# Folding the attention layer norm into centred projection weights, with x loaded already transposed and the start-up schedule rewritten as one table

A Trainium2 kernel in Tile, reviewed for correctness before it was run.

## The reference

~~~python
import numpy as np
import jax
import jax.numpy as jnp
def _softmax(x, axis=-1):
    return jax.nn.softmax(x, axis=axis)
def _gelu(x):
    return jax.nn.gelu(x, approximate=True)
def _silu(x):
    return jax.nn.silu(x)
def _sigmoid(x):
    return jax.nn.sigmoid(x)
def _layernorm(x, axis=-1, eps=1e-05):
    m = jnp.mean(x, axis=axis, keepdims=True)
    v = jnp.var(x, axis=axis, keepdims=True)
    return (x - m) / jnp.sqrt(v + eps)
def _scatter_add(tgt, idx, src, axis=0):
    return tgt.at[idx].add(src)
def _segment_sum(src, seg, n):
    return jax.ops.segment_sum(src, seg, n)
kernel_name = 'mk_seq_preln_d1_jaxref_r8_788ef5'
def setup_inputs(seed: int=0):
    np.random.seed(seed)
    _w = jnp.asarray
    def _L0_attn_setup():
        import jax, jax.numpy as jnp
        import numpy as np
        DIM = 256
        N_HEADS = 16
        HEAD_DIM = DIM // N_HEADS
        WINDOW = 32
        B, S = (2, 256)
        key = jax.random.key(seed)
        kx, kq, kk, kv, ko = jax.random.split(key, 5)
        bound = 1.0 / np.sqrt(DIM)
        x = jax.random.normal(kx, (B, S, DIM), dtype=jnp.float32)
        wq = jax.random.uniform(kq, (DIM, DIM), jnp.float32, -bound, bound)
        wk = jax.random.uniform(kk, (DIM, DIM), jnp.float32, -bound, bound)
        wv = jax.random.uniform(kv, (DIM, DIM), jnp.float32, -bound, bound)
        wo = jax.random.uniform(ko, (DIM, DIM), jnp.float32, -bound, bound)
        return {'x': x, 'wq': wq, 'wk': wk, 'wv': wv, 'wo': wo}
    _L0_attn_in = _L0_attn_setup()
    def _L0_ffn_setup():
        import jax, jax.numpy as jnp
        import numpy as np
        HIDDEN = 256
        INTER = 1024
        COMPRESSION = 128.9
        def _n_ctrl(out_size, in_size):
            return max(16, int(out_size * in_size / COMPRESSION))
        def _catmull_rom_grid(n_ctrl, n_samples):
            t = np.linspace(0.0, n_ctrl - 1.0, n_samples, dtype=np.float64)
            i = np.clip(np.floor(t).astype(np.int64), 0, n_ctrl - 2)
            f = (t - i).astype(np.float32)
            idx = np.stack([np.clip(i + k, 0, n_ctrl - 1) for k in (-1, 0, 1, 2)], axis=0)
            return (jnp.asarray(idx.astype(np.int32)), jnp.asarray(f))
        def spline_reconstruct(control_points, out_size, in_size):
            n = out_size * in_size
            idx, f = _catmull_rom_grid(control_points.shape[0], n)
            p0, p1, p2, p3 = (control_points[idx[0]], control_points[idx[1]], control_points[idx[2]], control_points[idx[3]])
            f2 = f * f
            f3 = f2 * f
            w = 0.5 * (2.0 * p1 + (p2 - p0) * f + (2.0 * p0 - 5.0 * p1 + 4.0 * p2 - p3) * f2 + (3.0 * p1 - p0 - 3.0 * p2 + p3) * f3)
            return w.reshape(out_size, in_size)
        key = jax.random.key(seed)
        k0, k1, k2, k3 = jax.random.split(key, 4)
        hidden_states = jax.random.normal(k0, (4, 256, HIDDEN), dtype=jnp.float32)
        gate_cp = jax.random.normal(k1, (_n_ctrl(INTER, HIDDEN),), dtype=jnp.float32) * 0.02
        up_cp = jax.random.normal(k2, (_n_ctrl(INTER, HIDDEN),), dtype=jnp.float32) * 0.02
        down_cp = jax.random.normal(k3, (_n_ctrl(HIDDEN, INTER),), dtype=jnp.float32) * 0.02
        return {'hidden_states': hidden_states, 'gate_cp': gate_cp, 'up_cp': up_cp, 'down_cp': down_cp}
    _L0_ffn_in = _L0_ffn_setup()
    _d = {'L0_attn_x': _L0_attn_in['x'], 'L0_attn_wq': _L0_attn_in['wq'], 'L0_attn_wk': _L0_attn_in['wk'], 'L0_attn_wv': _L0_attn_in['wv'], 'L0_attn_wo': _L0_attn_in['wo'], 'L0_ffn_gate_cp': _L0_ffn_in['gate_cp'], 'L0_ffn_up_cp': _L0_ffn_in['up_cp'], 'L0_ffn_down_cp': _L0_ffn_in['down_cp']}
    _x0 = _d['L0_attn_x']
    _d['L0_attn_x'] = jax.random.normal(jax.random.fold_in(jax.random.key(seed), 1), (16, 256, 256), dtype=_x0.dtype)
    del _x0
    return _d
def reference(L0_attn_x, L0_attn_wq, L0_attn_wk, L0_attn_wv, L0_attn_wo, L0_ffn_gate_cp, L0_ffn_up_cp, L0_ffn_down_cp):
    def _L0_attn_ref(x, wq, wk, wv, wo):
        import jax, jax.numpy as jnp
        import numpy as np
        DIM = 256
        N_HEADS = 16
        HEAD_DIM = DIM // N_HEADS
        WINDOW = 32
        B, S = (2, 256)
        b, s, d = x.shape
        scale = HEAD_DIM ** (-0.5)
        q = (x @ wq.T).reshape(b, s, N_HEADS, HEAD_DIM)
        k = (x @ wk.T).reshape(b, s, N_HEADS, HEAD_DIM)
        v = (x @ wv.T).reshape(b, s, N_HEADS, HEAD_DIM)
        scores = jnp.einsum('bihd,bjhd->bhij', q, k) * scale
        idx = jnp.arange(s)
        mask = idx[None, :] - idx[:, None] > WINDOW // 2
        scores = jnp.where(mask[None, None, :, :], -jnp.inf, scores)
        attn = jax.nn.softmax(scores, axis=-1)
        out = jnp.einsum('bhij,bjhd->bihd', attn, v).reshape(b, s, d)
        return out @ wo.T
    def _L0_ffn_ref(hidden_states, gate_cp, up_cp, down_cp):
        import jax, jax.numpy as jnp
        import numpy as np
        HIDDEN = 256
        INTER = 1024
        COMPRESSION = 128.9
        def _n_ctrl(out_size, in_size):
            return max(16, int(out_size * in_size / COMPRESSION))
        def _catmull_rom_grid(n_ctrl, n_samples):
            t = np.linspace(0.0, n_ctrl - 1.0, n_samples, dtype=np.float64)
            i = np.clip(np.floor(t).astype(np.int64), 0, n_ctrl - 2)
            f = (t - i).astype(np.float32)
            idx = np.stack([np.clip(i + k, 0, n_ctrl - 1) for k in (-1, 0, 1, 2)], axis=0)
            return (jnp.asarray(idx.astype(np.int32)), jnp.asarray(f))
        def spline_reconstruct(control_points, out_size, in_size):
            n = out_size * in_size
            idx, f = _catmull_rom_grid(control_points.shape[0], n)
            p0, p1, p2, p3 = (control_points[idx[0]], control_points[idx[1]], control_points[idx[2]], control_points[idx[3]])
            f2 = f * f
            f3 = f2 * f
            w = 0.5 * (2.0 * p1 + (p2 - p0) * f + (2.0 * p0 - 5.0 * p1 + 4.0 * p2 - p3) * f2 + (3.0 * p1 - p0 - 3.0 * p2 + p3) * f3)
            return w.reshape(out_size, in_size)
        gate_w = spline_reconstruct(gate_cp, INTER, HIDDEN)
        up_w = spline_reconstruct(up_cp, INTER, HIDDEN)
        down_w = spline_reconstruct(down_cp, HIDDEN, INTER)
        gate = jnp.einsum('bsh,ih->bsi', hidden_states, gate_w)
        up = jnp.einsum('bsh,ih->bsi', hidden_states, up_w)
        inter = jax.nn.silu(gate) * up
        return jnp.einsum('bsi,hi->bsh', inter, down_w)
    x = L0_attn_x
    x = x + _L0_attn_ref(_layernorm(x, axis=-1), L0_attn_wq, L0_attn_wk, L0_attn_wv, L0_attn_wo)
    x = x + _L0_ffn_ref(_layernorm(x, axis=-1), L0_ffn_gate_cp, L0_ffn_up_cp, L0_ffn_down_cp)
    return x
_drawn_inputs = setup_inputs
def setup_inputs(seed=0):
    import zlib
    import numpy as np
    out = dict(_drawn_inputs(seed))
    spreads = {}
    factors = {'L0_attn_wq': 4.059, 'L0_attn_wk': 3.93, 'L0_ffn_up_cp': 3.12, 'L0_ffn_down_cp': 3.291}
    for name, (base, spread) in spreads.items():
        noise = np.random.default_rng([zlib.crc32(name.encode()), seed]).standard_normal(out[name].shape)
        drawn = base * np.exp(spread * noise) if base else spread * noise
        out[name] = jnp.asarray(drawn.astype(out[name].dtype))
    for name, factor in factors.items():
        out[name] = (out[name] * factor).astype(out[name].dtype)
    return out
~~~

## The kernel before

This version passed the check below.

~~~python
from contextlib import ExitStack
from math import comb
import numpy as np
import concourse.bass as bass
import concourse.tile as tile
from concourse import mybir
from concourse.masks import make_identity
from concourse._compat import with_exitstack
F32 = mybir.dt.float32
BF16 = mybir.dt.bfloat16
AF = mybir.ActivationFunctionType
ALU = mybir.AluOpType
AX = mybir.AxisListType
PSUM = bass.MemoryType.PSUM
P = 128
B, S, DIM = 16, 256, 256
H, HD = 16, 16
G = 4
LOOK = 16
INTER = 1024
EPS = 1e-5
NEG = -1e30
NROW = 1024
N_CTRL = 2033
NPART = NROW // 2
JB = S + LOOK - P
HB = P // 2
I1 = P - LOOK
W1 = S - I1
M0 = P - LOOK
W0 = JB + HB + LOOK
def spline_tables():
    t = np.linspace(0.0, N_CTRL - 1.0, NROW * 256, dtype=np.float64)
    i = np.clip(np.floor(t).astype(np.int64), 0, N_CTRL - 2).reshape(NROW, 2, P)
    first = i[:, :, 0]
    second = i - first[:, :, None]
    assert second.min() == 0 and second.max() == 1
    step = (N_CTRL - 1.0) / (NROW * 256 - 1)
    mid = (256 * np.arange(NROW)[:, None] + P * np.arange(2) + 0.5 * (P - 1)) * step
    place, h = (np.arange(P) - 0.5 * (P - 1)) / HB, HB * step
    cubic = 0.5 * np.array(
        [[0, -1, 2, -1], [2, 0, -5, 3], [0, 1, 4, -3], [0, 0, -1, 1]], np.float64
    )
    tab = np.zeros((2, 2, 2, 4, 4, NPART + 2 * P))
    for kc in range(2):
        for piece in range(2):
            f = mid[:, kc] - first[:, kc] - piece
            for k in range(4):
                for p in range(4):
                    weight = sum(
                        cubic[k, n] * comb(n, p) * f ** (n - p) * h**p for n in range(p, 4)
                    )
                    for part in range(2):
                        to = tab[kc, piece, part, k, p]
                        to[0:NPART] = weight[NPART * part :][:NPART]
                        to[NPART + P * part :][:P] = place**p
    tab = tab.reshape(P, NPART + 2 * P).astype(np.float32)
    return first, second.transpose(2, 1, 0).astype(np.uint8), tab
class InOrder:
    def __init__(self, tc, engine):
        self.tc, self.engine = tc, engine
    def __getattr__(self, name):
        fn = getattr(self.engine, name)
        def call(*args, **kwargs):
            return self.tc.keep_in_program_order(fn(*args, **kwargs))
        return call
@with_exitstack
def block_kernel(
    ctx: ExitStack,
    tc: tile.TileContext,
    x: bass.AP,
    wqT: bass.AP,
    wkT: bass.AP,
    wvT: bass.AP,
    woT: bass.AP,
    cps: bass.AP,
    tab: bass.AP,
    second: bass.AP,
    out: bass.AP,
):
    nc = tc.nc
    pe, dve, act, pool, sp = (
        InOrder(tc, e) for e in (nc.tensor, nc.vector, nc.scalar, nc.gpsimd, nc.sync)
    )
    const = ctx.enter_context(tc.tile_pool(name="const", bufs=1))
    sb = ctx.enter_context(tc.tile_pool(name="sb", bufs=2))
    sb1 = ctx.enter_context(tc.tile_pool(name="sb1", bufs=1))
    sb4 = ctx.enter_context(tc.tile_pool(name="sb4", bufs=4))
    sb6 = ctx.enter_context(tc.tile_pool(name="sb6", bufs=6))
    sbx = ctx.enter_context(tc.tile_pool(name="sbx", bufs=10))
    dr = ctx.enter_context(tc.tile_pool(name="dr", bufs=2, space=bass.MemoryType.DRAM))
    ps_s = ctx.enter_context(tc.tile_pool(name="ps_s", bufs=1, space=PSUM))
    ps_f = ctx.enter_context(tc.tile_pool(name="ps_f", bufs=2, space=PSUM))
    ps_m = ctx.enter_context(tc.tile_pool(name="ps_m", bufs=2, space=PSUM))
    xs = {}
    def load_x(b, engine):
        xs[b] = sbx.tile([P, 2, DIM], F32, tag="x", name=f"x{b}")
        engine.dma_start(xs[b], x[b].rearrange("(c p) d -> p c d", p=P))
    AHEAD = 2
    load_x(0, sp)
    w_in = {}
    for nm, src in (("q", wqT), ("k", wkT), ("v", wvT), ("o", woT)):
        t = const.tile([P, 2, DIM], F32, tag=f"w{nm}", name=f"w{nm}")
        act.dma_start(t, src.rearrange("(kc p) o -> p kc o", p=P))
        w_in[nm] = t
    load_x(1, sp)
    tab_in = const.tile([P, NPART + 2 * P], F32, tag="tab", name="tab_in")
    sp.dma_start(tab_in, tab)
    cp_in = const.tile([P, 3, NPART], F32, tag="cp", name="cp_in")
    second_in = const.tile([P, 2, NROW], mybir.dt.uint8, tag="second", name="second_in")
    for w in range(3):
        sp.dma_start(cp_in[:, w, :], cps[w])
        if w == 0:
            load_x(2, sp)
            sp.dma_start(second_in, second)
    load_x(3, sp)
    ident = const.tile([P, P], F32, tag="ident", name="ident")
    make_identity(nc, ident)
    neghalf = const.tile([P, 2], F32, tag="neghalf", name="neghalf")
    pool.memset(neghalf, -0.5)
    mask0 = const.tile([P, JB], F32, tag="mask0", name="mask0")
    mask1 = const.tile([P, S], F32, tag="mask1", name="mask1")
    masks = (mask0, mask1)
    NQK = 3 + AHEAD
    qks = [
        const.tile([P, 2, G, S], F32, tag=f"qk{i}", name=f"qk{i}") for i in range(NQK)
    ]
    vs = [
        const.tile([P, 2, H, 32], F32, tag=f"v{i}", name=f"v{i}") for i in range(NQK)
    ]
    def scores_and_values(i):
        pool.memset(qks[i][:, 1], -1.0)
        pool.memset(vs[i], 0.0)
        pool.memset(vs[i][:, :, :, HD : HD + 1], 1.0)
    def constants():
        for t, n, first in ((mask0, JB, 0), (mask1, S, P)):
            pool.memset(t, 0.0)
            pool.affine_select(
                out=t, in_=t, compare_op=ALU.is_ge, fill=NEG, base=first + LOOK,
                pattern=[[-1, n]], channel_multiplier=1,
            )
    gateT = const.tile([P, 2, INTER], F32, tag="gateT", name="gateT")
    upT = const.tile([P, 2, INTER], F32, tag="upT", name="upT")
    downT = const.tile([P, 8, DIM], F32, tag="downT", name="downT")
    xns, xnTs, mxs, aus, aos, recs, x2s, x2Ts = ({} for _ in range(8))
    es, inters, qkcs = {}, {}, {}
    moments = {}
    def norm_stats(b, nm):
        stats = sb.tile([P, 2, 6], F32, tag=f"stats{nm}", name=f"stats{nm}{b}")
        mv = sb.tile([P, 2, 2], F32, tag=f"mv{nm}", name=f"mv{nm}{b}")
        for c in range(2):
            dve.bn_stats(stats[:, c, :], xs[b][:, c, :])
            dve.bn_aggr(mv[:, c, :], stats[:, c, :])
        rstd = sb.tile([P, 2], F32, tag=f"rstd{nm}", name=f"rstd{nm}{b}")
        dve.tensor_scalar_add(rstd, mv[:, :, 1], EPS)
        pool.tensor_tensor(rstd, rstd, neghalf, ALU.pow)
        moments[b, nm] = mv, rstd
    def normed(b, nm):
        mv, rstd = moments.pop((b, nm))
        xn = sb.tile([P, 2, DIM], F32, tag=f"xn{nm}", name=f"xn{nm}{b}")
        for c in range(2):
            dve.tensor_scalar(
                xn[:, c, :], xs[b][:, c, :], mv[:, c, 0:1], rstd[:, c : c + 1],
                ALU.subtract, ALU.mult,
            )
        return xn
    def transposed(src, dst, nm):
        pt = ps_m.tile([P, 2, S], F32, tag="m", name=f"p{nm}")
        for kc in range(2):
            for c in range(2):
                pe.transpose(
                    pt[:, kc, c * P : (c + 1) * P],
                    src[:, c, kc * P : (kc + 1) * P],
                    ident,
                )
        act.copy(dst, pt)
    def stats_a(b):
        norm_stats(b, "a")
    def norm_a(b):
        xns[b] = normed(b, "a")
    def turn_a(b):
        xnTs[b] = sb.tile([P, 2, S], F32, tag="xnT", name=f"xnT{b}")
        transposed(xns.pop(b), xnTs[b], f"ta{b}")
    def project_qk(b):
        qkcs[b] = qkc = sb.tile([P, 2, 2, S], F32, tag="qkc", name=f"qkc{b}")
        for i, nm in enumerate("qk"):
            pq = ps_m.tile([P, 2, S], F32, tag="m", name=f"p{nm}{b}")
            for oc in range(2):
                for kc in range(2):
                    pe.matmul(
                        pq[:, oc, :],
                        lhsT=w_in[nm][:, kc, oc * P : (oc + 1) * P],
                        rhs=xnTs[b][:, kc, :],
                        start=(kc == 0),
                        stop=(kc == 1),
                    )
            act.activation(
                qkc[:, i], pq, AF.Copy, scale=HD**-0.5 if nm == "q" else 1.0
            )
    def spread(b):
        qkc = qkcs.pop(b)
        for gg in range(2):
            for r in range(4):
                at = 64 * gg + 16 * r
                (act if b == 0 and r % 2 else sp).dma_start(
                    qks[b % NQK][32 * r : 32 * r + HD, :, gg::2, :], qkc[at : at + HD]
                )
    def project_v(b):
        pv = ps_m.tile([P, 2, DIM], F32, tag="m", name=f"pv{b}")
        for c in range(2):
            for kc in range(2):
                pe.matmul(
                    pv[:, c, :],
                    lhsT=xnTs[b][:, kc, c * P : (c + 1) * P],
                    rhs=w_in["v"][:, kc, :],
                    start=(kc == 0),
                    stop=(kc == 1),
                )
        for c in range(2):
            act.copy(
                vs[b % NQK][:, c, :, 0:HD],
                pv[:, c, :].rearrange("p (h d) -> p h d", d=HD),
            )
        del xnTs[b]
    tiles = [
        ps_s.tile([P, 2, 512], F32, tag=f"s{pr}", name=f"scores{pr}") for pr in range(2)
    ]
    def scores(qk, maxima, g, first, to, n):
        half = slice(first % P, first % P + HB)
        for r in range(4):
            q4 = slice(32 * r, 32 * r + HD + (0 if maxima else 1))
            on = 0 if maxima else 1
            pe.matmul(
                tiles[r // 2][half, r % 2, to : to + n],
                lhsT=qk[q4, on, g, first : first + HB],
                rhs=qk[q4, 1 - on, g, 0:n] if maxima else qk[q4, 0, g, S - n : S],
                start=True,
                stop=True,
            )
    def find_max(b, g, r, c, at, n):
        h = 4 * g + r
        seen = sb.tile([P, S], BF16, tag="seen", name=f"z{b}_{h}_{c}")
        dve.tensor_tensor_reduce(
            out=seen[:, 0:n],
            in0=tiles[r // 2][:, r % 2, at : at + n],
            in1=masks[c],
            scale=1.0,
            scalar=NEG,
            op0=ALU.add,
            op1=ALU.max,
            accum_out=mxs[b][:, c, h : h + 1],
        )
    def read(exponentials, maxima):
        for stage, pr in ((exponentials, 0), (maxima, 1), (exponentials, 1), (maxima, 0)):
            if stage:
                stage(pr)
    def inner(nb, tb, g):
        has_n, has_t = 0 <= nb < B, 0 <= tb < B
        qn, qt = qks[nb % NQK], qks[tb % NQK]
        if has_n:
            if g == 0:
                mxs[nb] = sb.tile([P, 2, H], F32, tag="mx", name=f"mx{nb}")
            scores(qn, True, g, P, S, P + HB + LOOK)
        if has_t:
            scores(qt, False, g, HB, HB - LOOK, S - HB + LOOK)
        if has_n:
            scores(qn, True, g, P + HB, S, S)
        if has_t:
            scores(qt, False, g, 0, 0, S)
        def exponentials(pr):
            e = sb6.tile([P, 2, S], F32, tag="e0", name=f"e0{tb}_{g}_{pr}")
            act.activation(e, tiles[pr][:, :, 0:S], AF.Exp)
            pool.affine_select(
                out=e[:, :, 0:M0], in_=e[:, :, 0:M0],
                compare_op=ALU.is_ge, fill=0.0, base=LOOK,
                pattern=[[0, 2], [1, M0]], channel_multiplier=-1,
            )
            es[tb, 0, g, pr] = e
        def maxima(pr):
            for r in (2 * pr, 2 * pr + 1):
                find_max(nb, g, r, 1, S, S)
        read(exponentials if has_t else None, maxima if has_n else None)
    def outer(nb, tb, g2):
        has_n, has_t = 0 <= nb < B, 0 <= tb < B
        qn, qt = qks[nb % NQK], qks[tb % NQK]
        for gi in range(2):
            g, at = 2 * g2 + gi, W0 * gi
            if has_n:
                scores(qn, True, g, 0, at, HB + LOOK)
                scores(qn, True, g, HB, at, P + LOOK)
            if has_t:
                scores(qt, False, g, P, at + HB + LOOK, W1)
                scores(qt, False, g, P + HB, at + JB, W1 - HB)
        def exponentials(pr):
            e = sb4.tile([P, 2, 2, W1], F32, tag="e1", name=f"e1{tb}_{g2}_{pr}")
            act.activation(
                e,
                tiles[pr][:, :, 0 : 2 * W0].rearrange("p r (g c) -> p r g c", g=2)[
                    :, :, :, W0 - W1 : W0
                ],
                AF.Exp,
            )
            pool.affine_select(
                out=e[:, :, :, 0:P], in_=e[:, :, :, 0:P],
                compare_op=ALU.is_ge, fill=0.0, base=I1 + LOOK - P,
                pattern=[[0, 2], [0, 2], [1, P]], channel_multiplier=-1,
            )
            es[tb, 1, g2, pr] = e
        def maxima(pr):
            for r in (2 * pr, 2 * pr + 1):
                for gi in range(2):
                    find_max(nb, 2 * g2 + gi, r, 0, W0 * gi, JB)
        read(exponentials if has_t else None, maxima if has_n else None)
    def turn_max(b):
        mx = mxs.pop(b)
        pm = ps_m.tile([H, S], F32, tag="m", name=f"pm{b}")
        for c in range(2):
            pe.transpose(pm[:, c * P : (c + 1) * P], mx[:, c, :], ident)
        mxT = sb.tile([H, S], F32, tag="mxT", name=f"mxT{b}")
        act.copy(mxT, pm)
        for g in range(G):
            sp.dma_start(qks[b % NQK][HD:P:32, 0, g, :], mxT[4 * g : 4 * g + 4, :])
    def values(b, g2):
        if g2 == 0:
            aus[b] = sb1.tile([P, G, S], F32, tag="au", name=f"au{b}")
        po = ps_m.tile([P, 2, S], F32, tag="m", name=f"po{b}_{g2}")
        for gg in range(2):
            g = 2 * g2 + gg
            for c, i, n in ((0, 0, S), (1, I1, W1)):
                for r in range(4):
                    pe.matmul(
                        po[32 * r : 32 * r + 32, gg, i : i + n],
                        lhsT=vs[b % NQK][:, c, 4 * g + r, :],
                        rhs=es[b, 1, g2, r // 2][:, r % 2, gg, :]
                        if c
                        else es[b, 0, g, r // 2][:, r % 2, :],
                        start=(c == 0),
                        stop=(c == 1),
                    )
        act.copy(aus[b][:, 2 * g2 : 2 * g2 + 2, :], po)
    def gather(b):
        au = aus[b]
        den = sb.tile([4 * H, 64], F32, tag="den", name=f"den{b}")
        for g in range(G):
            sp.dma_start(
                den[16 * g : 16 * g + 16, :],
                au[HD:P:32, g, :].rearrange("r (q c) -> r q c", q=4),
            )
        recs[b] = den
        aos[b] = sb.tile([P, 2, S], F32, tag="ac", name=f"ac{b}")
        gather_heads(b, 0)
    def gather_heads(b, gg):
        for r in range(4):
            at = 64 * gg + 16 * r
            sp.dma_start(aos[b][at : at + HD], aus[b][32 * r : 32 * r + HD, gg::2, :])
    def invert(b):
        den = recs.pop(b)
        rec = sb.tile([4 * H, 64], F32, tag="rec", name=f"rec{b}")
        dve.reciprocal(rec, den)
        rd = dr.tile([H, S], F32, tag="rd", name=f"rd{b}")
        sp.dma_start(rd.rearrange("h (q c) -> (h q) c", q=4), rec)
        gather_heads(b, 1)
        del aus[b]
        rb = sb.tile([P, 2, S], F32, tag="rb", name=f"rb{b}")
        for oc in range(2):
            sp.dma_start(
                rb[:, oc, :],
                rd[8 * oc : 8 * oc + 8, :].unsqueeze(1).to_broadcast([8, HD, S]),
            )
        recs[b] = rb
    def divide(b):
        dve.tensor_tensor(aos[b], aos[b], recs.pop(b), ALU.mult)
    def project_o(b):
        py = ps_m.tile([P, 2, DIM], F32, tag="m", name=f"py{b}")
        ao = aos.pop(b)
        for c in range(2):
            for kc in range(2):
                pe.matmul(
                    py[:, c, :],
                    lhsT=ao[:, kc, c * P : (c + 1) * P],
                    rhs=w_in["o"][:, kc, :],
                    start=(kc == 0),
                    stop=(kc == 1),
                )
        dve.tensor_tensor(xs[b], xs[b], py, ALU.add)
    def stats_f(b):
        norm_stats(b, "f")
    def norm_f(b):
        x2s[b] = normed(b, "f")
    def turn_f(b):
        x2Ts[b] = sb.tile([P, 2, S], F32, tag="x2T", name=f"x2T{b}")
        transposed(x2s.pop(b), x2Ts[b], f"tf{b}")
    def gate_up(b, i):
        if i == 0:
            inters[b] = sb1.tile([P, 8, S], F32, tag="inter", name=f"inter{b}")
        pp = []
        for nm, w in (("g", gateT), ("u", upT)):
            t = ps_f.tile([P, 2, S], F32, tag="f", name=f"p{nm}{b}_{i}")
            for ic in range(2):
                for kc in range(2):
                    at = (2 * i + ic) * P
                    pe.matmul(
                        t[:, ic, :],
                        lhsT=w[:, kc, at : at + P],
                        rhs=x2Ts[b][:, kc, :],
                        start=(kc == 0),
                        stop=(kc == 1),
                    )
            pp.append(t)
        th = sb.tile([P, 2, S], F32, tag="th", name=f"th{b}_{i}")
        act.activation(th, pp[0], AF.Tanh, scale=0.5)
        dve.scalar_tensor_tensor(th, th, 1.0, pp[0], ALU.add, ALU.mult)
        dve.tensor_tensor(inters[b][:, 2 * i : 2 * i + 2, :], th, pp[1], ALU.mult)
    def down(b, c):
        inter = inters[b]
        pd = ps_f.tile([P, DIM], F32, tag="f", name=f"pd{b}_{c}")
        for ic in range(8):
            pe.matmul(
                pd,
                lhsT=inter[:, ic, c * P : (c + 1) * P],
                rhs=downT[:, ic, :],
                start=(ic == 0),
                stop=(ic == 7),
            )
        dve.tensor_tensor(xs[b][:, c, :], xs[b][:, c, :], pd, ALU.add)
        to = out[b].rearrange("(c p) d -> p c d", p=P)
        if b == B - 1:
            sp.dma_start(to[:, c, :], xs[b][:, c, :])
        elif c == 1:
            sp.dma_start(to, xs.pop(b))
    def coefficients(w):
        dve.scalar_tensor_tensor(
            cp_in[:, w, :], cp_in[:, w, :], 0.5 if w == 2 else 1.0, tab_in[:, 0:NPART],
            ALU.mult, ALU.mult,
        )
    def spline(w, part):
        at = slice(NPART * part, NPART * part + NPART)
        places = tab_in[:, NPART + P * part : NPART + P * part + P]
        pw = [
            pool_.tile([P, NPART], F32, tag=tag, name=f"pw{w}_{part}_{kc}_{piece}")
            for kc, (pool_, tag) in enumerate(((ps_f, "f"), (ps_m, "m")))
            for piece in range(2)
        ]
        for q in range(4):
            rows = slice(32 * q, 32 * q + 32)
            pe.matmul(
                pw[q], lhsT=places[rows], rhs=cp_in[rows, w, :], start=True, stop=True
            )
        for kc in range(2):
            first, other, where = pw[2 * kc], pw[2 * kc + 1], second_in[:, kc, at]
            if w < 2:
                to = (gateT, upT)[w][:, kc, at]
            else:
                to = downT[:, kc::2, NPART // 4 * part : NPART // 4 * (part + 1)]
                first, other, where = (
                    t.rearrange("p (o q) -> p q o", q=4) for t in (first, other, where)
                )
            act.copy(to, first)
            dve.copy_predicated(to, where, other)
    def do(stage, b, *args):
        if 0 <= b < B:
            stage(b, *args)
    heads = {
        (0, 7): (0, 6),
        (1, 1): (1, 0), (1, 4): (1, 2), (1, 5): (1, 2), (1, 6): (0, 5), (1, 7): (0, 5),
        (2, 1): (1, 0), (2, 3): (1, 6), (2, 5): (1, 1), (2, 6): (0, 4),
        (3, 3): (0, 5), (3, 6): (0, 6),
    }
    parts = iter([(w, part) for part in range(2) for w in range(2)] + [(2, 0), (2, 1)])
    def keep_running(n):
        run = ps_f.tile([P, 2 * S], F32, tag="f", name="run")
        for _ in range(n):
            pe.matmul(run[:, 0:P], lhsT=ident, rhs=ident, start=True, stop=True)
    def fill(s, gap):
        n, idle = heads.get((s, gap), (0, 0))
        if idle:
            keep_running(idle)
        for _ in range(n):
            spline(*next(parts))
        alone = s > B
        late = s >= B - AHEAD
        for what, at in (
            ((gate_up, s - 4, 1), 1),
            ((gate_up, s - 4, 2), 2 if late else 3),
            ((gate_up, s - 4, 3), 3 if late else 4),
            ((down, s - 4, 0), 4 if alone else 5),
            ((down, s - 4, 1), 5 if alone else 6),
            ((gate_up, s - 3, 0), 7),
        ):
            if at == gap:
                do(*what)
    projections = {
        (0, 1): ((stats_a, 1),),
        (0, 2): (
            (norm_a, 1), (coefficients, 0), (coefficients, 1), (stats_a, 2),
            (scores_and_values, 1), (scores_and_values, 2), (project_qk, 0), (spread, 0),
        ),
        (0, 4): ((turn_a, 1), (norm_a, 2)),
        (0, 6): ((project_v, 0),),
        (1, 1): ((turn_a, 2), (coefficients, 2)),
        (1, 2): ((project_qk, 1), (spread, 1)),
        (1, 3): ((project_qk, 2), (spread, 2), (scores_and_values, 3)),
        (1, 6): ((project_v, 1),),
        (1, 7): ((stats_a, 3), (norm_a, 3), (project_v, 2)),
        (2, 1): ((turn_a, 3), (stats_a, 4), (scores_and_values, 4)),
        (2, 2): ((norm_a, 4), (project_qk, 3), (spread, 3)),
        (2, 4): ((turn_a, 4),),
        (2, 6): ((project_v, 3),),
        (2, 7): ((stats_a, 5), (norm_a, 5), (project_qk, 4)),
        (3, 1): ((turn_a, 5), (stats_a, 6)),
        (3, 2): ((norm_a, 6), (spread, 4), (project_qk, 5), (spread, 5)),
        (3, 3): ((project_v, 4),),
        (3, 4): ((turn_a, 6),),
        (3, 6): ((project_v, 5),),
    }
    def project(s, gap):
        if s < 4:
            todo = projections.get((s, gap), ())
        else:
            pb = s + AHEAD
            todo = {
                1: ((stats_a, pb + 1),),
                2: ((norm_a, pb + 1), (project_qk, pb), (spread, pb)),
                4: ((turn_a, pb + 1),),
                6: ((project_v, pb),),
            }.get(gap, ())
        for stage, b in todo:
            do(stage, b)
    for t in tiles:
        dve.memset(t, 0.0)
    keep_running(12)
    scores_and_values(0)
    constants()
    stats_a(0)
    norm_a(0)
    turn_a(0)
    for s in range(B + 4):
        nb, tb, ob = s - 1, s - 2, s - 3
        inner(nb, tb, 0)
        do(values, ob, 1)
        do(gather, ob)
        project(s, 1)
        fill(s, 1)
        inner(nb, tb, 1)
        do(invert, ob)
        if s + 2 + AHEAD < B:
            load_x(s + 2 + AHEAD, sp)
        project(s, 2)
        fill(s, 2)
        outer(nb, tb, 0)
        project(s, 3)
        fill(s, 3)
        inner(nb, tb, 2)
        do(values, tb, 0)
        project(s, 4)
        do(divide, ob)
        fill(s, 4)
        inner(nb, tb, 3)
        do(project_o, ob)
        do(stats_f, ob)
        fill(s, 5)
        do(norm_f, ob)
        outer(nb, tb, 1)
        fill(s, 6)
        do(turn_f, ob)
        project(s, 6)
        do(turn_max, nb)
        project(s, 7)
        fill(s, 7)
def kernel(**inputs):
    import concourse.bacc as bacc
    from concourse.bass_utils import run_bass_kernel_spmd
    arrays = {"x": np.ascontiguousarray(inputs["L0_attn_x"])}
    for nm in ("wq", "wk", "wv", "wo"):
        arrays[nm + "T"] = np.ascontiguousarray(np.asarray(inputs["L0_attn_" + nm]).T)
    first, second, tab = spline_tables()
    at = first.T.reshape(2, 1, 2, 1, NPART) + np.arange(2).reshape(1, 2, 1, 1, 1)
    at = np.clip(at + np.arange(-1, 3).reshape(1, 1, 1, 4, 1), 0, N_CTRL - 1)
    cps = np.empty((3, 2, 2, 2, 4, 4, NPART), np.float32)
    for w, nm in enumerate(("gate", "up", "down")):
        cps[w] = np.asarray(inputs[f"L0_ffn_{nm}_cp"])[at][:, :, :, :, None]
    arrays["cps"] = cps.reshape(3, P, NPART)
    arrays["tab"], arrays["second"] = tab, np.ascontiguousarray(second)
    nc = bacc.Bacc("TRN2", target_bir_lowering=False, num_devices=1)
    args = [
        nc.dram_tensor(n, a.shape, mybir.dt.from_np(a.dtype), kind="ExternalInput").ap()
        for n, a in arrays.items()
    ]
    out = nc.dram_tensor("out", (B, S, DIM), F32, kind="ExternalOutput").ap()
    with tile.TileContext(nc) as tc:
        block_kernel(tc, *args, out)
    r = run_bass_kernel_spmd(nc, [arrays], core_ids=[0])
    return r.results[0]["out"]
~~~

## The change

The attention norm and its on-chip transposes are removed for every batch but the first. x arrives already transposed from DRAM, wq, wk and wv have their input-dimension mean subtracted once on chip, and each token's reciprocal deviation is applied after the projection. For q and k that factor is broadcast through a DRAM tile; for v it is a per-partition scale. The softmax scale moves into the exponentials, and the start-up work (spline parts, PE warm-up, early projections) is merged into one table, `early`, driven by `project`.

~~~diff
--- before.py
+++ after.py
@@ -68,8 +68,9 @@
 def block_kernel(
     ctx: ExitStack,
     tc: tile.TileContext,
     x: bass.AP,
+    xT: bass.AP,
     wqT: bass.AP,
     wkT: bass.AP,
     wvT: bass.AP,
     woT: bass.AP,
@@ -84,41 +85,50 @@
     )
     const = ctx.enter_context(tc.tile_pool(name="const", bufs=1))
     sb = ctx.enter_context(tc.tile_pool(name="sb", bufs=2))
     sb1 = ctx.enter_context(tc.tile_pool(name="sb1", bufs=1))
+    sb3 = ctx.enter_context(tc.tile_pool(name="sb3", bufs=3))
     sb4 = ctx.enter_context(tc.tile_pool(name="sb4", bufs=4))
     sb6 = ctx.enter_context(tc.tile_pool(name="sb6", bufs=6))
     sbx = ctx.enter_context(tc.tile_pool(name="sbx", bufs=10))
     dr = ctx.enter_context(tc.tile_pool(name="dr", bufs=2, space=bass.MemoryType.DRAM))
     ps_s = ctx.enter_context(tc.tile_pool(name="ps_s", bufs=1, space=PSUM))
     ps_f = ctx.enter_context(tc.tile_pool(name="ps_f", bufs=2, space=PSUM))
     ps_m = ctx.enter_context(tc.tile_pool(name="ps_m", bufs=2, space=PSUM))
     xs = {}
-    def load_x(b, engine):
+    def load_x(b):
         xs[b] = sbx.tile([P, 2, DIM], F32, tag="x", name=f"x{b}")
-        engine.dma_start(xs[b], x[b].rearrange("(c p) d -> p c d", p=P))
+        sp.dma_start(xs[b], x[b].rearrange("(c p) d -> p c d", p=P))
+    xTs = {}
+    def load_xT(b):
+        xTs[b] = sb3.tile([P, 2, S], F32, tag="xT", name=f"xT{b}")
+        sp.dma_start(xTs[b], xT[b].rearrange("(kc p) t -> p kc t", p=P))
     AHEAD = 2
-    load_x(0, sp)
+    load_x(0)
     w_in = {}
     for nm, src in (("q", wqT), ("k", wkT), ("v", wvT), ("o", woT)):
         t = const.tile([P, 2, DIM], F32, tag=f"w{nm}", name=f"w{nm}")
         act.dma_start(t, src.rearrange("(kc p) o -> p kc o", p=P))
         w_in[nm] = t
-    load_x(1, sp)
+    load_x(1)
     tab_in = const.tile([P, NPART + 2 * P], F32, tag="tab", name="tab_in")
     sp.dma_start(tab_in, tab)
     cp_in = const.tile([P, 3, NPART], F32, tag="cp", name="cp_in")
     second_in = const.tile([P, 2, NROW], mybir.dt.uint8, tag="second", name="second_in")
-    for w in range(3):
-        sp.dma_start(cp_in[:, w, :], cps[w])
-        if w == 0:
-            load_x(2, sp)
-            sp.dma_start(second_in, second)
-    load_x(3, sp)
+    sp.dma_start(cp_in[:, 0, :], cps[0])
+    load_x(2)
+    load_xT(1)
+    sp.dma_start(second_in, second)
+    sp.dma_start(cp_in[:, 1, :], cps[1])
+    load_xT(2)
+    load_x(3)
+    sp.dma_start(cp_in[:, 2, :], cps[2])
     ident = const.tile([P, P], F32, tag="ident", name="ident")
     make_identity(nc, ident)
     neghalf = const.tile([P, 2], F32, tag="neghalf", name="neghalf")
     pool.memset(neghalf, -0.5)
+    means = const.tile([P, P], F32, tag="means", name="means")
+    pool.memset(means, 1.0 / DIM)
     mask0 = const.tile([P, JB], F32, tag="mask0", name="mask0")
     mask1 = const.tile([P, S], F32, tag="mask1", name="mask1")
     masks = (mask0, mask1)
     NQK = 3 + AHEAD
@@ -141,24 +151,24 @@
             )
     gateT = const.tile([P, 2, INTER], F32, tag="gateT", name="gateT")
     upT = const.tile([P, 2, INTER], F32, tag="upT", name="upT")
     downT = const.tile([P, 8, DIM], F32, tag="downT", name="downT")
-    xns, xnTs, mxs, aus, aos, recs, x2s, x2Ts = ({} for _ in range(8))
+    mxs, aus, aos, recs, x2s, x2Ts = ({} for _ in range(6))
     es, inters, qkcs = {}, {}, {}
     moments = {}
     def norm_stats(b, nm):
         stats = sb.tile([P, 2, 6], F32, tag=f"stats{nm}", name=f"stats{nm}{b}")
         mv = sb.tile([P, 2, 2], F32, tag=f"mv{nm}", name=f"mv{nm}{b}")
         for c in range(2):
             dve.bn_stats(stats[:, c, :], xs[b][:, c, :])
             dve.bn_aggr(mv[:, c, :], stats[:, c, :])
-        rstd = sb.tile([P, 2], F32, tag=f"rstd{nm}", name=f"rstd{nm}{b}")
+        rstd = sb4.tile([P, 2], F32, tag=f"rstd{nm}", name=f"rstd{nm}{b}")
         dve.tensor_scalar_add(rstd, mv[:, :, 1], EPS)
         pool.tensor_tensor(rstd, rstd, neghalf, ALU.pow)
         moments[b, nm] = mv, rstd
-    def normed(b, nm):
+    def normed(b, nm, tag):
         mv, rstd = moments.pop((b, nm))
-        xn = sb.tile([P, 2, DIM], F32, tag=f"xn{nm}", name=f"xn{nm}{b}")
+        xn = sb.tile([P, 2, DIM], F32, tag=f"xn{tag}", name=f"xn{nm}{b}")
         for c in range(2):
             dve.tensor_scalar(
                 xn[:, c, :], xs[b][:, c, :], mv[:, c, 0:1], rstd[:, c : c + 1],
                 ALU.subtract, ALU.mult,
@@ -175,13 +185,32 @@
                 )
         act.copy(dst, pt)
     def stats_a(b):
         norm_stats(b, "a")
-    def norm_a(b):
-        xns[b] = normed(b, "a")
-    def turn_a(b):
-        xnTs[b] = sb.tile([P, 2, S], F32, tag="xnT", name=f"xnT{b}")
-        transposed(xns.pop(b), xnTs[b], f"ta{b}")
+    def norm_first():
+        xTs[0] = sb3.tile([P, 2, S], F32, tag="xT", name="xT0")
+        transposed(normed(0, "a", "f"), xTs[0], "ta0")
+    sums = {}
+    def sum_weights(nm):
+        sums[nm] = ps_f.tile([P, DIM], F32, tag="f", name=f"sum{nm}")
+        for kc in range(2):
+            pe.matmul(
+                sums[nm], lhsT=means, rhs=w_in[nm][:, kc, :], start=(kc == 0), stop=(kc == 1)
+            )
+    def center(nm):
+        for kc in range(2):
+            dve.tensor_tensor(
+                w_in[nm][:, kc, :], w_in[nm][:, kc, :], sums[nm], ALU.subtract
+            )
+    factors, across = {}, {}
+    def send_factors(b):
+        _, factors[b] = moments.pop((b, "a"))
+        across[b] = dr.tile([S], F32, tag="ra", name=f"ra{b}")
+        sp.dma_start(across[b].rearrange("(c p) -> p c", p=P), factors[b])
+    def spread_factors(b):
+        to = sb3.tile([P, S], F32, tag="fa", name=f"fa{b}")
+        sp.dma_start(to, across[b].unsqueeze(0).to_broadcast([P, S]))
+        across[b] = to
     def project_qk(b):
         qkcs[b] = qkc = sb.tile([P, 2, 2, S], F32, tag="qkc", name=f"qkc{b}")
         for i, nm in enumerate("qk"):
             pq = ps_m.tile([P, 2, S], F32, tag="m", name=f"p{nm}{b}")
@@ -189,15 +218,18 @@
                 for kc in range(2):
                     pe.matmul(
                         pq[:, oc, :],
                         lhsT=w_in[nm][:, kc, oc * P : (oc + 1) * P],
-                        rhs=xnTs[b][:, kc, :],
+                        rhs=xTs[b][:, kc, :],
                         start=(kc == 0),
                         stop=(kc == 1),
                     )
-            act.activation(
-                qkc[:, i], pq, AF.Copy, scale=HD**-0.5 if nm == "q" else 1.0
-            )
+            if b == 0:
+                act.copy(qkc[:, i], pq)
+            else:
+                dve.tensor_tensor(
+                    qkc[:, i], pq, across[b].unsqueeze(1).to_broadcast([P, 2, S]), ALU.mult
+                )
     def spread(b):
         qkc = qkcs.pop(b)
         for gg in range(2):
             for r in range(4):
@@ -210,19 +242,21 @@
         for c in range(2):
             for kc in range(2):
                 pe.matmul(
                     pv[:, c, :],
-                    lhsT=xnTs[b][:, kc, c * P : (c + 1) * P],
+                    lhsT=xTs[b][:, kc, c * P : (c + 1) * P],
                     rhs=w_in["v"][:, kc, :],
                     start=(kc == 0),
                     stop=(kc == 1),
                 )
         for c in range(2):
-            act.copy(
+            act.activation(
                 vs[b % NQK][:, c, :, 0:HD],
                 pv[:, c, :].rearrange("p (h d) -> p h d", d=HD),
-            )
-        del xnTs[b]
+                AF.Copy,
+                scale=1.0 if b == 0 else factors[b][:, c : c + 1],
+            )
+        del xTs[b]
     tiles = [
         ps_s.tile([P, 2, 512], F32, tag=f"s{pr}", name=f"scores{pr}") for pr in range(2)
     ]
     def scores(qk, maxima, g, first, to, n):
@@ -268,9 +302,9 @@
         if has_t:
             scores(qt, False, g, 0, 0, S)
         def exponentials(pr):
             e = sb6.tile([P, 2, S], F32, tag="e0", name=f"e0{tb}_{g}_{pr}")
-            act.activation(e, tiles[pr][:, :, 0:S], AF.Exp)
+            act.activation(e, tiles[pr][:, :, 0:S], AF.Exp, scale=HD**-0.5)
             pool.affine_select(
                 out=e[:, :, 0:M0], in_=e[:, :, 0:M0],
                 compare_op=ALU.is_ge, fill=0.0, base=LOOK,
                 pattern=[[0, 2], [1, M0]], channel_multiplier=-1,
@@ -298,8 +332,9 @@
                 tiles[pr][:, :, 0 : 2 * W0].rearrange("p r (g c) -> p r g c", g=2)[
                     :, :, :, W0 - W1 : W0
                 ],
                 AF.Exp,
+                scale=HD**-0.5,
             )
             pool.affine_select(
                 out=e[:, :, :, 0:P], in_=e[:, :, :, 0:P],
                 compare_op=ALU.is_ge, fill=0.0, base=I1 + LOOK - P,
@@ -385,9 +420,9 @@
         dve.tensor_tensor(xs[b], xs[b], py, ALU.add)
     def stats_f(b):
         norm_stats(b, "f")
     def norm_f(b):
-        x2s[b] = normed(b, "f")
+        x2s[b] = normed(b, "f", "f")
     def turn_f(b):
         x2Ts[b] = sb.tile([P, 2, S], F32, tag="x2T", name=f"x2T{b}")
         transposed(x2s.pop(b), x2Ts[b], f"tf{b}")
     def gate_up(b, i):
@@ -459,25 +494,14 @@
             dve.copy_predicated(to, where, other)
     def do(stage, b, *args):
         if 0 <= b < B:
             stage(b, *args)
-    heads = {
-        (0, 7): (0, 6),
-        (1, 1): (1, 0), (1, 4): (1, 2), (1, 5): (1, 2), (1, 6): (0, 5), (1, 7): (0, 5),
-        (2, 1): (1, 0), (2, 3): (1, 6), (2, 5): (1, 1), (2, 6): (0, 4),
-        (3, 3): (0, 5), (3, 6): (0, 6),
-    }
-    parts = iter([(w, part) for part in range(2) for w in range(2)] + [(2, 0), (2, 1)])
+    parts = ((0, 0), (1, 0), (0, 1), (1, 1), (2, 0), (2, 1))
     def keep_running(n):
         run = ps_f.tile([P, 2 * S], F32, tag="f", name="run")
         for _ in range(n):
             pe.matmul(run[:, 0:P], lhsT=ident, rhs=ident, start=True, stop=True)
     def fill(s, gap):
-        n, idle = heads.get((s, gap), (0, 0))
-        if idle:
-            keep_running(idle)
-        for _ in range(n):
-            spline(*next(parts))
         alone = s > B
         late = s >= B - AHEAD
         for what, at in (
             ((gate_up, s - 4, 1), 1),
@@ -488,53 +512,66 @@
             ((gate_up, s - 3, 0), 7),
         ):
             if at == gap:
                 do(*what)
-    projections = {
-        (0, 1): ((stats_a, 1),),
+    def part(i):
+        spline(*parts[i])
+    early = {
+        (0, 1): ((stats_a, 1), (send_factors, 1)),
         (0, 2): (
-            (norm_a, 1), (coefficients, 0), (coefficients, 1), (stats_a, 2),
-            (scores_and_values, 1), (scores_and_values, 2), (project_qk, 0), (spread, 0),
+            (project_qk, 0), (spread, 0), (coefficients, 0), (coefficients, 1), (center, "q"),
+            (sum_weights, "k"), (stats_a, 2), (scores_and_values, 1), (scores_and_values, 2),
         ),
-        (0, 4): ((turn_a, 1), (norm_a, 2)),
-        (0, 6): ((project_v, 0),),
-        (1, 1): ((turn_a, 2), (coefficients, 2)),
+        (0, 6): (
+            (project_v, 0), (sum_weights, "v"), (center, "k"), (center, "v"), (keep_running, 1),
+            (spread_factors, 1), (send_factors, 2), (spread_factors, 2),
+        ),
+        (1, 1): ((part, 0), (coefficients, 2)),
         (1, 2): ((project_qk, 1), (spread, 1)),
         (1, 3): ((project_qk, 2), (spread, 2), (scores_and_values, 3)),
-        (1, 6): ((project_v, 1),),
-        (1, 7): ((stats_a, 3), (norm_a, 3), (project_v, 2)),
-        (2, 1): ((turn_a, 3), (stats_a, 4), (scores_and_values, 4)),
-        (2, 2): ((norm_a, 4), (project_qk, 3), (spread, 3)),
-        (2, 4): ((turn_a, 4),),
-        (2, 6): ((project_v, 3),),
-        (2, 7): ((stats_a, 5), (norm_a, 5), (project_qk, 4)),
-        (3, 1): ((turn_a, 5), (stats_a, 6)),
-        (3, 2): ((norm_a, 6), (spread, 4), (project_qk, 5), (spread, 5)),
-        (3, 3): ((project_v, 4),),
-        (3, 4): ((turn_a, 6),),
-        (3, 6): ((project_v, 5),),
+        (1, 4): ((keep_running, 2), (part, 1)),
+        (1, 5): ((keep_running, 2), (part, 2)),
+        (1, 6): ((keep_running, 5), (project_v, 1)),
+        (1, 7): (
+            (stats_a, 3), (send_factors, 3), (spread_factors, 3), (keep_running, 4),
+            (project_v, 2), (keep_running, 1),
+        ),
+        (2, 1): ((part, 3), (stats_a, 4), (send_factors, 4), (scores_and_values, 4)),
+        (2, 2): ((project_qk, 3), (spread, 3), (spread_factors, 4)),
+        (2, 3): ((keep_running, 6), (part, 4)),
+        (2, 5): ((keep_running, 1), (part, 5)),
+        (2, 6): ((keep_running, 4), (project_v, 3)),
+        (2, 7): ((stats_a, 5), (send_factors, 5), (spread_factors, 5), (project_qk, 4)),
+        (3, 1): ((stats_a, 6),),
+        (3, 2): ((spread, 4), (project_qk, 5), (spread, 5), (send_factors, 6)),
+        (3, 3): ((keep_running, 5), (project_v, 4)),
+        (3, 4): ((spread_factors, 6),),
+        (3, 6): ((keep_running, 5), (project_v, 5)),
     }
     def project(s, gap):
         if s < 4:
-            todo = projections.get((s, gap), ())
-        else:
-            pb = s + AHEAD
-            todo = {
-                1: ((stats_a, pb + 1),),
-                2: ((norm_a, pb + 1), (project_qk, pb), (spread, pb)),
-                4: ((turn_a, pb + 1),),
-                6: ((project_v, pb),),
-            }.get(gap, ())
-        for stage, b in todo:
-            do(stage, b)
+            for stage, what in early.get((s, gap), ()):
+                stage(what)
+            return
+        pb = s + AHEAD
+        for stage, b, at in (
+            (stats_a, pb + 1, 1),
+            (project_qk, pb, 2),
+            (spread, pb, 2),
+            (send_factors, pb + 1, 2),
+            (spread_factors, pb + 1, 4),
+            (project_v, pb, 6),
+        ):
+            if at == gap:
+                do(stage, b)
     for t in tiles:
         dve.memset(t, 0.0)
     keep_running(12)
     scores_and_values(0)
     constants()
     stats_a(0)
-    norm_a(0)
-    turn_a(0)
+    sum_weights("q")
+    norm_first()
     for s in range(B + 4):
         nb, tb, ob = s - 1, s - 2, s - 3
         inner(nb, tb, 0)
         do(values, ob, 1)
@@ -543,9 +580,11 @@
         fill(s, 1)
         inner(nb, tb, 1)
         do(invert, ob)
         if s + 2 + AHEAD < B:
-            load_x(s + 2 + AHEAD, sp)
+            load_x(s + 2 + AHEAD)
+        if 3 <= s + 1 + AHEAD < B:
+            load_xT(s + 1 + AHEAD)
         project(s, 2)
         fill(s, 2)
         outer(nb, tb, 0)
         project(s, 3)
@@ -570,8 +609,9 @@
 def kernel(**inputs):
     import concourse.bacc as bacc
     from concourse.bass_utils import run_bass_kernel_spmd
     arrays = {"x": np.ascontiguousarray(inputs["L0_attn_x"])}
+    arrays["xT"] = np.ascontiguousarray(np.asarray(inputs["L0_attn_x"]).transpose(0, 2, 1))
     for nm in ("wq", "wk", "wv", "wo"):
         arrays[nm + "T"] = np.ascontiguousarray(np.asarray(inputs["L0_attn_" + nm]).T)
     first, second, tab = spline_tables()
     at = first.T.reshape(2, 1, 2, 1, NPART) + np.arange(2).reshape(1, 2, 1, 1, 1)
~~~

## The check

The check is the build for the chip, then a run in the instruction-level simulator with its race detector on. The run must end, and the outputs must be finite and agree with the reference within bounds. The ways it can end:

A. it passes
B. a data race: two accesses to the same memory (SBUF, PSUM or DRAM) that nothing orders, a PSUM bank conflict among them
C. a semaphore race: a wait that different increments can meet, or an increment or clear that is not ordered with a wait and can change what the wait sees
D. deadlock or hang: instructions wait on each other for ever, whether the build finds the cycle, the simulator stops, or the run times out
E. NaN or inf turns up in an output or on the way
F. wrong values: finite, but they differ from the reference by more than the check allows
G. a read of memory that was never written or still holds another tile's data, or an access out of bounds
H. the build refuses the kernel: no space, an operand or instruction that the hardware rules do not allow, or a check of the builder such as low-precision accumulation
I. the chip stops the program with an error

## The review, before the run

**Algebra.** `means` holds 1/DIM, so `sum_weights` gives each weight column's mean on all partitions, and `center` subtracts it. Then rstd · x·(w − mean w) equals the normed projection. Batch 0 uses normalised x with uncentred weights, which is also right. Each `sum_weights` precedes its `center`, and the batch 0 projections precede it too.

**Scale.** q is no longer scaled. The maxima and the −1 row are in the same unscaled units, and both exponentials take `scale=HD**-0.5`. Consistent.

**Factor layout.** `"(c p) -> p c"` puts `factors[p, c]` at token 128c+p, matching the token axis of `pq`. v uses `factors[b][:, c : c + 1]` on token partitions. Correct.

**xT slots (3).** The first writes run 1, 2, 0, 3, 4, and so on.
- `load_xT(3)` waits on SP for `project_v(0)`, and `load_xT(4)` waits for `project_v(1)`.
- PE reaches both without any later SP transfer: `project_qk(2)` needs qkc0, which is freed by `spread(0)`, ahead of `load_xT(4)`. This is slow, not a cycle.
- In steady state `load_xT(s+3)` needs `project_v(s)`, done two steps earlier.

**Other slots.**
- rstd has 4 slots: `stats_a(5)` at (2,7) needs `project_v(1)` at (1,6).
- `fa` has 3; each reuse follows its last reader.
- ps_f runs run, sumq, sumk, sumv, run, and each is freed by an earlier `center` or by PE itself.

**Space.** SBUF comes to about 200.5 KiB per partition, against about 208 usable. PSUM is still 4+2+2 banks.

**Builder doubts.** `dr.tile([S], ...)` is one-dimensional, and `send_factors` writes DRAM with a last-dimension step of 128. `AF.Copy` takes a pointer scale. None of these forms appears in the previous version.

**The schedule: least trust.** Formerly `fill(s, gap)` consumed `heads` and was called for gaps 1 to 7, including `fill(s, 5)`. Now the spline parts sit in `early`, read only by `project(s, gap)`. The main loop calls `project` for gaps 1, 2, 3, 4, 6 and 7. After `do(stats_f, ob)` there is only `fill(s, 5)`, and no hunk adds `project(s, 5)`. Two entries are therefore never looked up:
- `(1, 5): ((keep_running, 2), (part, 2))`
- `(2, 5): ((keep_running, 1), (part, 5))`

`parts[2]` is (0,1), the second half of the gate weights: `gateT[:, kc, 512:1024]`. `parts[5]` is (2,1), the second half of the down weights: `downT[:, kc::2, 128:256]`. `spline` is the only writer of either tile, and nothing clears them first. The old iterator took whichever part came next; the new indices are fixed, so nothing makes up for a skipped entry.

`gate_up(0, 2)` runs at s=4, gap 3, with `at = (2 * i + ic) * P`, that is 512 and 640. It reads `gateT` columns nobody wrote. These are const-pool bytes with no earlier tile, so the simulator supplies NaN. The matmul puts NaN in PSUM, tanh carries it into `inter`, and `down` accumulates it over all of `ic` 0..7 into every element of x. The unwritten half of `downT` also spoils output columns 128 to 255 directly.

The dependency tracker has no writer to wait for, so neither a race nor a deadlock follows. Finite wrong values are unlikely because the fill is NaN. The open question is whether the tool reports the unwritten read itself or the NaN it produces.

A: 3%
B: 1%
C: 1%
D: 2%
E: 48%
F: 2%
G: 34%
H: 8%
I: 1%

Forecast: E

## The result

The version read memory that it had not written, or went out of bounds.

~~~text
RuntimeError: Attempt to read data for sbuf tensor gateT_136 (id: 34) accessed memory that's uninitialized
~~~

## The repair

A later version passed the same check. Against the failing version:

~~~diff
--- before.py
+++ after.py
@@ -545,7 +545,7 @@
         (3, 2): ((spread, 4), (project_qk, 5), (spread, 5), (send_factors, 6)),
         (3, 3): ((keep_running, 5), (project_v, 4)),
         (3, 4): ((spread_factors, 6),),
-        (3, 6): ((keep_running, 5), (project_v, 5)),
+        (3, 6): ((keep_running, 4), (project_v, 5)),
     }
     def project(s, gap):
         if s < 4:
@@ -597,12 +597,16 @@
         inner(nb, tb, 3)
         do(project_o, ob)
         do(stats_f, ob)
+        project(s, 5)
         fill(s, 5)
         do(norm_f, ob)
         outer(nb, tb, 1)
         fill(s, 6)
+        if s == 3:
+            project(s, 6)
         do(turn_f, ob)
-        project(s, 6)
+        if s != 3:
+            project(s, 6)
         do(turn_max, nb)
         project(s, 7)
         fill(s, 7)
~~~

## Which parts matter

Each of these was run through the same check:

- only the part of the repair at lines 548 to 548 (from `(3, 6): ((keep_running, 5), (project_v, 5)),`) of the failing version: read memory that it had not written, or went out of bounds, as before
- only the part of the repair at lines 600 to 600 (from `fill(s, 5)`) of the failing version: passed the check
- only the part of the repair at lines 604 to 605 (from `do(turn_f, ob)`) of the failing version: read memory that it had not written, or went out of bounds, as before

## Why

**The fault.** The change moved the six spline parts out of `fill` and into the table `early`, which only `project(s, gap)` reads. Before the change, `fill` looked up `heads.get((s, gap), (0, 0))`, and `fill` was called at every gap from 1 to 7. The main loop of the failing version calls `project` at gaps 1, 2, 3, 4, 6 and 7. After `do(stats_f, ob)` it goes straight to `fill(s, 5)`.

Two keys of `early` are therefore never looked up:

- `(1, 5): ((keep_running, 2), (part, 2))`
- `(2, 5): ((keep_running, 1), (part, 5))`

The `keep_running` calls only issue matmuls on `ident`, and nothing reads their result. The parts matter. `parts[2]` is `(0, 1)`, which writes `gateT[:, kc, at]` for columns 512 to 1023. `parts[5]` is `(2, 1)`, which writes columns 128 to 255 of `downT`. `spline` is the only writer of both tiles, and no memset covers them. The old `next(parts)` handed out whichever part came next; the fixed indices do not make up for a lost call.

**How the message arises.** `gate_up` reads `gateT` columns from `at = (2 * i + ic) * P`.

- `gate_up(0, 0)` runs at s=3, gap 7, and reads columns 0 to 255.
- `gate_up(0, 1)` runs at s=4, gap 1, and reads columns 256 to 511. Part 0, listed at `(1, 1)`, wrote both of these ranges.
- `gate_up(0, 2)` runs at s=4, gap 3, where `at` is 512 and 640. Nothing has written those columns.

The matmul that takes `w[:, kc, at : at + P]` as `lhsT` is the first reader of unwritten weights, and the simulator stops on `gateT_136`. The first read of the `downT` hole is in `down(0, 0)`, at s=4, gap 5. That is later, which agrees with the message naming `gateT`.

**The repair.** The added `project(s, 5)` before `fill(s, 5)` makes both keys reachable. Part 2 then runs at s=1 and part 5 at s=2, well before their readers. `early` has no gap-5 entry for s=0 or s=3. For s of 4 and more the list in `project` has no stage at 5, so the call adds only these two entries. The run with this part alone passed. It is a real cure, since the missing weights are now computed and the values agree with the reference.

The other two parts have nothing to do with the fault. Changing `(keep_running, 5)` to 4 at `(3, 6)` drops one warm-up matmul. Moving `project(s, 6)` ahead of `turn_f` for s=3 only reorders work. Each alone failed with the same class.

**Not settled.** The message names the tensor but not the instruction, so `gate_up(0, 2)` follows from counting through the code. That the `downT` hole would stop the run by itself was not run.

## On a chip

It would do harm on a chip too: the matmuls would take whatever bytes lie in half of `gateT` and half of `downT` as weights, so every batch's output would be wrong unless those bytes happened to be the right weights. This rests on the code, which has no other writer for those columns; what unwritten SBUF holds on a chip is not shown, and no chip run is shown.

## The review in hindsight

The review named the cause exactly but chose another letter. It listed the gaps at which `project` is called, found the two unreachable keys, and counted to `gate_up(0, 2)` at s=4, gap 3 as the first reader of `gateT` columns 512 and up. The named tensor and the run with `project(s, 5)` alone bear this out.

The step that went wrong is "The matmul puts NaN in PSUM, tanh carries it". It assumed that the read goes through and that only the resulting NaN is noticed. The review itself left this as "The open question" and then leaned to E.

The question was which failure comes first. A read of never-written memory is case G as worded, and it precedes any NaN made from it, so G was the better choice on the cause already found.

The passing run also settles the "Builder doubts": the one-dimensional DRAM tile, the strided factor write and the pointer scale were all accepted.

## What to carry to other kernels

When work moves from one dispatch table to another, list the keys of the new table and the (step, gap) pairs at which its reader is really called, and compare the two sets. A table read with `.get(..., ())` drops an unreachable entry without any error. For a tile filled piece by piece, match each piece to a call that runs before the first reader of those columns. In this run the simulator reported the unwritten piece as an uninitialized read, under the tile's name; nothing here shows that a chip would report it.
